# A change to a kernel

A Trainium2 kernel in raw Bass. Each change is traced through the code before it is run; then its result is given, and at the end why.

## The inputs

From the reference program:

~~~python
kernel_name = 'mk_seq_postln_d1_jaxref_r8_7d66d2'
~~~

The reference program's inputs, by name, type and shape:

~~~text
L0_attn_x: float32 [4, 1024, 256]
L0_attn_in_proj_w: float32 [1160, 256]
L0_attn_conv_w: float32 [640, 4]
L0_attn_conv_b: float32 [640]
L0_attn_dt_bias: float32 [8]
L0_attn_A_log: float32 [8]
L0_attn_D: float32 [8]
L0_attn_ssm_norm_w: float32 [512]
L0_attn_out_proj_w: float32 [256, 512]
L0_attn_norm_mamba_w: float32 [256]
L0_attn_norm_moe_w: float32 [256]
L0_attn_gate_w: float32 [8, 256]
L0_attn_w1: float32 [8, 1024, 256]
L0_attn_w2: float32 [8, 256, 1024]
L0_attn_sp1_w: float32 [128, 256]
L0_attn_sp1_b: float32 [128]
L0_attn_sp2_w: float32 [128, 128]
L0_attn_sp2_b: float32 [128]
L0_attn_harm_w: float32 [5, 128]
L0_attn_harm_b: float32 [5]
L0_attn_unc_w: float32 [1, 128]
L0_attn_unc_b: float32 [1]
L0_attn_tox_w: float32 [1, 128]
L0_attn_tox_b: float32 [1]
L0_ffn_w_gate: int8 [256, 1024]
L0_ffn_w_up: int8 [256, 1024]
L0_ffn_w_down: int8 [1024, 256]
L0_ffn_s_gate: float32 [1024]
L0_ffn_s_up: float32 [1024]
L0_ffn_s_down: float32 [256]
~~~

## The kernel

This version passes the check below. Parts that the changes do not touch are left out, as marked.

~~~python
from contextlib import ExitStack
import concourse.bass as bass
from concourse import mybir
F32 = mybir.dt.float32
F32R = mybir.dt.float32r
I32 = mybir.dt.int32
U32 = mybir.dt.uint32
I8 = mybir.dt.int8
ALU = mybir.AluOpType
ACT = mybir.ActivationFunctionType
AX = mybir.AxisListType
P = 128
D = 256
# ... lines 14 to 27 left out
CH = GT // P
NG = T // GT
# ... lines 30 to 59 left out
def wait(eng, sem, value):
    if value > 0:
        eng.wait_ge(sem, value)
# ... lines 63 to 65 left out
NQ = CH * NG
SEQ = L // P
LA_T, DECAYS, CONVS, X_INS, XMS = 2, 4, 3, 3, 3
# ... lines 69 to 80 left out
    def __call__(self, instruction, passed=None):
# ... lines 82 to 96 left out
def whole_layer(nc, io, dram, cst, routing, lasting, out):
    ctx, mamba_mem, expert_mem, ffn_mem = ExitStack(), ExitStack(), ExitStack(), ExitStack()
    with ctx:
# ... lines 100 to 105 left out
        with mamba_mem:
# ... lines 107 to 109 left out
            x_in = sb("x_in", [P, X_INS, CH, D])
# ... lines 111 to 129 left out
            x_len = sb("x_len", [P, CH])
# ... lines 131 to 133 left out
            stat = sb("stat", [P, 3, CH])
# ... lines 135 to 152 left out
            h1 = sb("h1", [P, 2, D])
            x_res = sb("x_res", [P, 2, CH, D])
# ... lines 155 to 200 left out
        with ffn_mem:
# ... lines 202 to 217 left out
            f_norm = sb("norm", [P, 3, CH])
# ... lines 219 to 240 left out
        s = {n: sem(n) for n in (
            "filled", "constants_ready", "weights_in", "a_in", "conv_in", "small_in", "w_split", "a_exp", "a_ready", "iota_ready",
            "x_loaded0", "x_loaded1", "x_loaded2", "ss_ready", "ms_ready", "rs_ready", "xn_ready", "ht_done",
# ... lines 244 to 248 left out
            "yg_ready", "yss_ready", "sum_done", "out_done", "ms2_ready", "rs2_ready", "h1_ready",
            "xres_ready", "hss_ready", "ms3_ready", "rs3_ready", "xm_ready",
            "gate_in", "gate_link", "wg_done", "wg_ready", "xlen_ready", "xgate_ready", "logit_ready", "route_link", "hot_ready", "rank_done", "rank_read", "rows_ready", "back_ready",
            "xres_stored", "xm_sent0", "xm_sent1", "counts_link", "back_filled")}
        es = {n: sem("e_" + n) for n in (
            "w_in", "w0_split", "w_split", "w_ready", "pad_filled", "x_in", "xt_done", "x_hi_ready",
            "x_lo_ready", "h_done", "h_act_ready", "h_hi_ready", "h_lo_ready", "y_done", "y_out",
            "y_stored", "pool_passed", "pe_passed", "w8_in", "share_exp", "share_link", "ffn_w_ready")}
        fs = {n: sem("f_" + n) for n in (
            "scales_in", "back_in0", "back_in1", "res_in0", "res_in1", "mixed_one", "mixed_both",
            "mix_stats", "mix_moments", "var_ready", "rs_ready", "shift_ready", "x1_ready",
# ... lines 260 to 294 left out
        def _(sp):
            def load(g):
                wait(sp, s["xres_ready"], CH * (g - X_INS + 1))
                sp.dma_start(x_in[:, g % X_INS], io["x"][g]).then_inc(s[f"x_loaded{g % X_INS}"], 16)
# ... lines 299 to 305 left out
            def fetch(q):
                g, c = divmod(q, CH)
# ... lines 308 to 313 left out
            def store(g):
                wait(sp, s["xres_stored"], 16 * g)
                sp.wait_ge(s["xres_ready"], CH * (g + 1))
                sp.dma_start(dram["x_res"][g], x_res[:, g % 2]).then_inc(s["xres_stored"], 16)
# ... lines 318 to 338 left out
            def rows_in(row, i):
                sp.wait_ge(es["xt_done"], i + 1)
                sp.dma_start(x_rows[:], dram["sent"][bass.ds(row, ROWS), :].rearrange("(r p) d -> p r d", p=P))\
                    .then_inc(es["x_in"], 16)
            for it in range(-4, NQ):
# ... lines 344 to 350 left out
                if w == 1 and 0 <= g - 2:
                    if g - 2 + X_INS < NG:
                        load(g - 2 + X_INS)
# ... lines 354 to 375 left out
            sp.wait_ge(s["xres_stored"], 16 * NG)
            def f_fetch(g):
                if g >= 2:
                    sp.wait_ge(fs["mixed_one"], g - 1)
                sp.dma_start(f_res[:, g % 2], dram["x_res"][g]).then_inc(fs[f"res_in{g % 2}"], 16)
# ... lines 381 to 387 left out
            def half_in(row, i):
                sp.wait_ge(es["xt_done"], i + 1)
                sp.dma_start(x_rows[:, 0, :], dram["sent"][bass.ds(row, P), :]).then_inc(es["x_in"], 16)
# ... lines 391 to 406 left out
            sp.wait_ge(s["back_filled"], 16 * (MAX_ITEMS - FILLED))
            for g in range(2, NG):
                f_fetch(g)
            for g in range(NG - 1):
                f_store(g)
            for j, (c, end) in enumerate(PIECES):
                sp.wait_ge(fs["end_out"], j + 1)
                sp.dma_start(out[NG - 1][:, c:end], f_out[:, 1, c:end]).then_inc(fs["out_stored1"], 16)
            sp.wait_ge(fs["out_stored0"], 16 * (NG // 2))
            sp.wait_ge(fs["out_stored1"], 16 * (NG // 2 - 1 + len(PIECES)))
        @block.gpsimd
        def _(pool):
            for n in ("ident", "le", "gt", "lt", "ones"):
                i = nc.gpsimd.memset(cst[n][:], 0.0 if n == "ident" else 1.0)
            i.then_inc(s["filled"], 1)
            pool.wait_ge(s["filled"], 1)
            for n, op, mult, step in (("ident", ALU.not_equal, 1, -1), ("le", ALU.is_ge, -1, 1),
                                      ("gt", ALU.is_gt, 1, -1), ("lt", ALU.is_gt, -1, 1)):
                m = cst[n][:]
                nc.gpsimd.affine_select(out=m, in_=m, compare_op=op, fill=1.0 if n == "ident" else 0.0,
                                        base=0, pattern=[[step, P]], channel_multiplier=mult)
            nc.gpsimd.memset(zero1[:], 0.0)
            nc.gpsimd.memset(zeros[:].bitcast(F32), 0.0)
            nc.gpsimd.memset(half[:], -0.5).then_inc(s["constants_ready"], 1)
            pool.wait_ge(s["constants_ready"], 1)
            nc.gpsimd.iota(iota_e[:], pattern=[[1, NE]], base=0, channel_multiplier=0,
                           allow_small_or_imprecise_dtypes=True).then_inc(s["iota_ready"], 1)
            nc.gpsimd.iota(base_e[:], pattern=[[REGION, NE]], base=0, channel_multiplier=0,
                           allow_small_or_imprecise_dtypes=True).then_inc(s["iota_ready"], 1)
            def norm(g):
                pool.wait_ge(s["ms_ready"], g + 1)
                nc.gpsimd.tensor_tensor(stat[:, 2, :], stat[:, 1, :], half[:], ALU.pow)\
                    .then_inc(s["rs_ready"], 1)
            def spread(g, c, part):
                n = CH * g + c
                if part == 0:
                    pool.wait_ge(s["la_hi_ready"], g + 1)
                    wait(pool, s["seg_done"], 2 * (n - LA_T + 1))
                else:
# ... lines 446 to 451 stand in the diff
                wait(pool, s["xend_ready"], keeps(CH * (g - 1)))
                nc.gpsimd.tensor_tensor(dt_end[:, g % 2], dt[:, g % 2], pex[:, g % 2, 32:64], ALU.mult).then_inc(s["dtend_ready"], 1)
            def decayed_state(q):
                pool.wait_ge(s["state_ready"], keeps(q))
                pool.wait_ge(s["pex_ready"], q // CH + 1)
                at = 2 * CH * NH + q % CH * NH // 2
                nc.gpsimd.tensor_tensor(state_p[:], state[:], bcast(pex[:, q // CH % 2, at:at + NH // 2], 2, HD),
                                        ALU.mult).then_inc(s["statep_ready"], 1)
            def y_norm(q):
                pool.wait_ge(s["ms2_ready"], q + 1)
                nc.gpsimd.tensor_tensor(tail_stat[:, q % 2, 2:3], tail_stat[:, q % 2, 1:2], half[:, 0:1], ALU.pow)\
                    .then_inc(s["rs2_ready"], 1)
            def h1_norm(q):
                pool.wait_ge(s["ms3_ready"], q + 1)
                nc.gpsimd.tensor_tensor(rs3_all[:, q:q + 1], tail_stat[:, q % 2, 4:5], half[:, 0:1], ALU.pow)\
                    .then_inc(s["rs3_ready"], 1)
            def send(g, chunks):
                if chunks[0] == 0:
                    pool.wait_ge(s["rows_ready"], g + 1)
                    wait(pool, s[f"xm_sent{g % 2}"], 16 * 2 * CH * (g // 2))
                for c in chunks:
                    pool.wait_ge(s["xm_ready"], CH * g + c + 1)
                    for k in range(2):
                        n = 2 * c + k
                        nc.gpsimd.indirect_dma_start(
                            out=dram["sent"], out_offset=bass.IndirectOffsetOnAxis(ap=row_u[:, g % 2, n:n + 1], axis=0),
                            in_=xm[:, g % XMS, c, :], in_offset=None).then_inc(s[f"xm_sent{g % 2}"], 16)
            pool_passed = Pass(pool, es["pool_passed"])
            def load_weights(e, source):
                pool.wait_ge(es["w_ready"], 2 * e)
                pool.dma_start(stage[:], io["w12"][source]).then_inc(es["w_in"], 16)
            def split(e, par):
                pool.wait_ge(es["w_in"], 16 * (e + 1))
                pool_passed()
                for n in range(2):
                    t = slice(n * half_w, (n + 1) * half_w)
                    nc.gpsimd.tensor_copy(ew_hi[par][:, t], stage[:, t]).then_inc(es["w_split"], 1)
                    pool.wait_ge(es["w_split"], 2 * e + n - 1)
                    nc.gpsimd.tensor_tensor(ew_lo[par][:, t], stage[:, t], ew_hi[par][:, t].bitcast(F32),
                                            ALU.subtract).then_inc(es["w_ready"], 1)
            for it in range(-7, NQ):
                g, w = window(it)
                ahead = 0 <= g < NG
                if it == NQ - CH:
                    pool.wait_ge(s["xbc_ready"], KC * NG)
                    pool.wait_ge(s["z_done"], NQ)
                    pool.dma_start(stage[:], io["w12"][0]).then_inc(es["w_in"], 16)
                if 0 <= it < NQ and 0 < it % SEQ < SEQ - 1:
                    decayed_state(it)
                if 0 <= it < NQ:
# ... lines 502 to 511 stand in the diff
                    send(g - 3, (1,))
                if w == 0 and 0 <= g - 4:
# ... lines 514 to 526 stand in the diff
            send(NG - 2, (1, 2, 3))
            load_weights(1, 1)
            send(NG - 1, (0, 1, 2, 3))
            pool.wait_ge(s["counts_link"], 1 + COUNT_LINKS)
            split(1, 1)
            load_weights(2, 2)
            pool_passed.times = NE // 2 - 1
            with pool.Fori(1, NE // 2) as pair:
                for par in range(2):
                    e = 2 * pair + par
                    freed = pool.value_load(table[0:1, bass.ds(FIRST - 1 + e, 1)], min_val=0,
                                            max_val=MAX_ITEMS + EARLY)
                    pool.wait_ge(es["y_done"], freed + 1)
                    split(e, par)
                    if par == 0:
                        load_weights(e + 1, e + 1)
                    else:
                        load_weights(e + 1, pool.snap((e + 1) % NE))
            pool.wait_ge(es["w_in"], 16 * (NE + 1))
            pool_passed.done()
            sent_by(pool, NG)
            def f_gather(g, share_of=range(2 * CH)):
                if g >= 2:
                    pool.wait_ge(fs["mixed_both"], g - 1)
                for n in share_of:
                    at = 2 * CH * g + n
                    nc.gpsimd.indirect_dma_start(
                        out=f_back[:, g % 2, n // 2, n % 2, :], out_offset=None, in_=dram["back"],
                        in_offset=bass.IndirectOffsetOnAxis(ap=f_rows[:, at:at + 1], axis=0))\
                        .then_inc(fs[f"back_in{g % 2}"], 16)
            def f_deviation(g, tile, ready, read, done):
                pool.wait_ge(fs[ready], g + 1)
                if g:
                    pool.wait_ge(fs[read], g)
                nc.gpsimd.tensor_tensor(tile[:, 1], tile[:, 0], half[:], ALU.pow).then_inc(fs[done], 1)
            ended = pool.value_load(table[0:1, FIRST + NE:FIRST + NE + 1], min_val=EARLY,
                                    max_val=MAX_ITEMS + EARLY)
            need = [pool.value_load(table[0:1, NEED + k:NEED + k + 1], min_val=1, max_val=MAX_ITEMS + EARLY)
                    for k in range(2)]
            pool.wait_ge(s["back_ready"], 1)
# ... lines 567 to 572 left out
            f_deviation(0, f_norm, "var_ready", "x1_ready", "rs_ready")
            f_deviation(1, f_norm, "var_ready", "x1_ready", "rs_ready")
# ... lines 575 to 577 left out
            for g in range(NG + 1):
                if 1 <= g and g + 1 < NG:
                    f_deviation(g + 1, f_norm, "var_ready", "x1_ready", "rs_ready")
# ... lines 581 to 590 left out
        def _(act):
            def squares(g):
                out = xm[:, 1] if g == 1 else x_norm
                act.wait_ge(s[f"x_loaded{g % X_INS}"], 16 * (g // X_INS + 1))
                wait(act, s["ms_ready"], g)
                if g != 1:
                    wait(act, s["ht_done"], KD * g)
                for c in range(CH):
                    nc.scalar.activation(out[:, c], x_in[:, g % X_INS, c, :], ACT.Square,
                                         accum_out=stat[:, 0, c:c + 1]).then_inc(s["ss_ready"], 1)
# ... lines 601 to 606 left out
            def norm(g):
                act.wait_ge(s["rs_ready"], g + 1)
                act.wait_ge(s["ht_done"], KD * g)
                for c in range(CH):
                    nc.scalar.activation(x_norm[:, c, :], x_in[:, g % X_INS, c, :], ACT.Copy, scale=stat[:, 2, c:c + 1])\
                        .then_inc(s["xn_ready"], 1)
# ... lines 613 to 664 left out
            def skip_in(q):
                g, c = divmod(q, CH)
# ... lines 667 to 674 left out
            def h1_squares(q):
                act.wait_ge(s["h1_ready"], q + 1)
                wait(act, s["hss_ready"], q)
                wait(act, s["ms3_ready"], q - 1)
                nc.scalar.activation(h1_sq[:], h1[:, q % 2], ACT.Square, accum_out=tail_stat[:, q % 2, 3:4])\
                    .then_inc(s["hss_ready"], 1)
            def normalize(q):
                g, c = divmod(q, CH)
# ... lines 683 to 685 left out
                nc.scalar.activation(xm[:, g % XMS, c, :], h1[:, q % 2], ACT.Copy, scale=rs3_all[:, q:q + 1])\
# ... lines 687 to 700 left out
                                         scale=moe_w[:, k:k + 1]).then_inc(es["x_hi_ready"], 1)
            def silu(i, p):
                act.wait_ge(es["h_done"], pairs * i + p + 1)
                if p == 0:
                    act.wait_ge(es["y_done"], i + 1)
                nc.scalar.activation(flat(eh_hi[:, 2 * p:2 * p + 2]), h_ps[p][:], ACT.Silu)\
                    .then_inc(es["h_hi_ready"], 1)
                nc.scalar.activation(h_ps[p][:], h_ps[p][:], ACT.Silu)\
                    .then_inc(es["h_act_ready"], 1)
            def silu_half(i, p):
                act.wait_ge(es["h_done"], pairs * i + p + 1)
                if p == 0:
                    act.wait_ge(es["y_done"], i + 1)
                h = h_ps[p][:].rearrange("p (n t) -> p n t", n=2)[:, :, 0:P]
                nc.scalar.activation(eh_hi[:, 2 * p:2 * p + 2, 0:P], h, ACT.Silu).then_inc(es["h_hi_ready"], 1)
                nc.scalar.activation(h, h, ACT.Silu).then_inc(es["h_act_ready"], 1)
            def y_store_half(i, at):
                act.wait_ge(es["y_stored"], 16 * (i + 1))
                act.wait_ge(es["y_done"], i + 2)
                nc.scalar.activation(y_rows[:, 0, :], ey_ps[0][:, 0:D], ACT.Copy).then_inc(es["y_out"], RT)
                act.wait_ge(es["y_out"], RT * (i + 1) + 1)
                act.dma_start(dram["back"][bass.ds(at * P, P), :], y_rows[:, 0, :]).then_inc(es["y_stored"], 16)
            def y_store(i, at):
                act.wait_ge(es["y_stored"], 16 * (i + 1))
                act.wait_ge(es["y_done"], i + 2)
                for r in range(RT):
                    nc.scalar.activation(y_rows[:, r, :], ey_ps[r][:, 0:D], ACT.Copy).then_inc(es["y_out"], 1)
                act.wait_ge(es["y_out"], RT * (i + 1) + 1)
                act.dma_start(dram["back"][bass.ds(at * P, ROWS), :]
                              .rearrange("(r p) d -> p r d", p=P), y_rows[:]).then_inc(es["y_stored"], 16)
            for it in range(-7, NQ):
                g, w = window(it)
                ahead, scan = 0 <= g < NG, 0 <= it < NQ
                if w == 0 and ahead:
                    h_parts(g)
                    if g == 0:
                        squares(1)
                        act.wait_ge(s["small_in"], 16 * SMALL_DMAS)
                if ahead and w == 1:
# ... lines 740 to 747 stand in the diff
                if ahead and w == 3:
                    conv_out(g, 3)
                    conv_out(g, 4)
# ... lines 751 to 756 stand in the diff
                    if ahead:
                        raw_out(g, 0)
                        tap(g, 0)
                    if 0 <= g - 1 < NG:
                        seg_exp(g - 1, 2)
                if ahead and w == 1:
                    raw_out(g, 2)
                    raw_out(g, 3)
                    tap(g, 2)
                if ahead and w == 2:
                    z_out(g, 0)
                    z_out(g, 1)
                if ahead and w == 3:
                    sums_exp(g)
                    seg_exp(g, 0)
                    seg_exp(g, 1)
                if 0 <= it - 2:
                    normalize(it - 2)
                if 0 <= it + 1 < NQ and (it + 1) % SEQ != SEQ - 1:
                    b_out(it + 1)
                if w == 3 and 1 <= g + 1 < NG:
                    norm(g + 1)
                if 0 <= it - 1 < NQ:
                    h1_squares(it - 1)
                if w == 0:
                    if 0 <= g - 1 < NG:
                        seg_exp(g - 1, 3, (0,))
                    if ahead:
                        raw_out(g, 1)
                        softplus(g)
                    if 0 <= g - 1 < NG:
                        seg_exp(g - 1, 3, (1,))
                    if 0 <= g - 3 < NG - 1:
                        rank_out(g - 3)
                    if ahead:
                        tap(g, 1)
                if ahead and w == 1:
                    raw_out(g, 4)
                    tap(g, 3)
                if ahead and w == 2:
# ... lines 797 to 880 left out
            for n in range(NG * KF):
                g, f = divmod(n, KF)
# ... lines 883 to 907 left out
        def _(pe):
# ... lines 909 to 1029 left out
            def front(q):
                g, c = divmod(q, CH)
                t = slice(c * P, (c + 1) * P)
                if c == 0:
                    pe.wait_ge(s["xbc_ready"], KC * (g + 1))
                    pe.wait_ge(s[f"c_moved{g % 2}"], 16 * C_DMAS * (g // 2 + 1))
                wait(pe, s["xdt_ready"], q)
                wait(pe, s["xend_ready"], keeps(q))
                for k in range(KI):
                    nc.tensor.transpose(x_ps[:, k * P:(k + 1) * P], xbc[:, g % 2, k, t], ident[:])
                wait(pe, s["b_ready"], keeps(q))
                wait(pe, s["m_ready"], q)
                wait(pe, s["ms2_ready"], q - 1)
                nc.tensor.transpose(bt_ps, xbc[:, g % 2, KC - 1, t], ident[:])
                mm(cb_ps, xbc[:, g % 2, KC - 1, t], c_low[:, g % 2, t], start=True, stop=True)\
                    .then_inc(s["s1_done"], 1)
            def out_proj(q):
                pe.wait_ge(s["yg_ready"], q + 1)
                wait(pe, s["h1_ready"], q)
# ... lines 1049 to 1076 left out
            def x_transposes(i):
                pe.wait_ge(es["x_in"], 16 * (i + 1))
# ... lines 1079 to 1111 left out
            for it in range(-7, NQ):
                g, w = window(it)
                ahead, scan = 0 <= g < NG, 0 <= it < NQ
# ... lines 1115 to 1120 left out
                if ahead and w == 0:
# ... lines 1122 to 1126 left out
                if 0 <= it + 1 < NQ:
                    front(it + 1)
                if 0 <= it + 1 < NQ and w != 3:
                    open_sums(it + 1)
                if w == 0:
                    if ahead:
# ... lines 1133 to 1137 left out
                    if ahead:
                        dt_proj(g, 2)
                        dt_proj(g, 3)
                if ahead and w == 1:
                    tile(g, 2)
                    tile(g, 3)
                if ahead and w == 2:
                    z_tile(g, 0)
                    z_tile(g, 1)
                if ahead and w == 3:
# ... lines 1148 to 1152 left out
                if w == 0:
                    if 0 <= g - 1 < NG:
                        seg(g - 1, 3, (0,))
                    if ahead:
# ... lines 1157 to 1161 left out
                if ahead and w == 1:
                    tile(g, 4)
                if ahead and w == 2:
# ... lines 1165 to 1242 left out
                                  max_val=MAX_ITEMS + EARLY)
            for k in range(LAST):
                i = ended + k
                pe.wait_ge(es["x_lo_ready"], KD * (i + 1))
                for p in range(pairs):
                    pe.wait_ge(es["h_lo_ready"], pairs * i + 1)
                    up(1, p)
                if k < LAST - 1:
                    x_transposes(i + 1)
                else:
                    f_transposes(0)
                down(i, 1)
            for g in range(NG):
                for f in range(KF):
                    f_unit(g, f)
                    if g and f:
                        f_down(g - 1, f - 1)
                    if g and f == KF - 1:
                        f_down(g - 1, f)
                    if f == (4 if g else 5) and g + 1 < NG:
                        f_transposes(g + 1)
            for f in range(KF):
                f_down(NG - 1, f)
        @block.vector
        def _(dve):
            tt, stt, ts = nc.vector.tensor_tensor, nc.vector.scalar_tensor_tensor, nc.vector.tensor_scalar
            dve.sem_inc(es["h_lo_ready"], 1)
            nc.vector.memset(table[:, 0:FIRST], 0)
            nc.vector.memset(table[:, FIRST:FIRST + 1], EARLY)
            nc.vector.memset(table[:, FIRST + 1:], 0)
            nc.vector.memset(raw[:, 0, :, 0:TAPS - 1], 0.0).then_inc(s["halo_ready"], 1)
            nc.vector.memset(sums_e[:], 0.0)
            nc.vector.memset(la_pad[:], 0.0)
            nc.vector.memset(c_low[NS:2 * NS], 0.0)
            def moment(g):
                dve.wait_ge(s["ss_ready"], CH * (g + 1))
                ts(stat[:, 1, :], stat[:, 0, :], 1.0 / D, RMS_EPS, ALU.mult, ALU.add)\
                    .then_inc(s["ms_ready"], 1)
            def norm(g):
                dve.wait_ge(s["rs_ready"], g + 1)
# ... lines 1283 to 1291 stand in the diff
                    dve.wait_ge(s["h_hi_ready"], KD * g + k + 1)
                    tt(h_lo[:, k], proj_ps[1 - k][:], h_hi[:, k].bitcast(F32), ALU.subtract)\
                        .then_inc(s["h_lo_ready"], 1)
            def scales():
                dve.wait_ge(s["iota_ready"], 2)
                dve.wait_ge(s["small_in"], 16 * SMALL_DMAS)
                nc.vector.tensor_copy(run[:, 0, :], base_e[:]).then_inc(s["counts_link"], 1)
                nc.vector.tensor_copy(gt_r[:], gt[:])
                for k in range(KI):
                    ts(w_out[:, k, 0:D], w_out[:, k, 0:D], ssm_w[:, k:k + 1], None, ALU.mult)
            def gate_columns():
                dve.wait_ge(s["wg_done"], 1)
                for k in range(KI):
                    i = ts(w_out[:, k, D:OUT_W], wg_ps[:, k], ssm_w[:, k:k + 1], None, ALU.mult)
                i.then_inc(s["wg_ready"], 1)
            def softplus_in(g):
                link = Link(dve, s["soft_link"], SOFT_LINKS * g)
                v = pre[:, :, 0:NH]
                dve.wait_ge(s["dt_done"], g + 1)
                link(tt(pre[:], dt_ps[:, :, 0], dt_bias[:], ALU.add))
                link(tt(pre[:], dt_ps[:, :, 1], pre[:], ALU.add))
                stt(soft[:, 1].rearrange("p (c h) -> p c h", c=CH), v, -1.0, v, ALU.mult, ALU.min).then_inc(s["soft_in"], 1)
                dve.wait_ge(s["xlen_ready"], g + 1)
                tt(x_gate[:, g % 3], pre[:, :, NH:DTG], bcast(x_len[:], 2, NE), ALU.mult).then_inc(s["xgate_ready"], 1)
            def softplus_out(g):
                link = Link(dve, s["soft_link"], SOFT_LINKS * g + 2)
                v, u, ln = pre[:, :, 0:NH], soft[:, 2], soft[:, 3]
                p, m, d = soft[:, 4], soft[:, 5], soft[:, 6]
                dve.wait_ge(s["soft_exp"], 2 * (g + 1))
                link(ts(p, u, -0.25, 1.0 / 3, ALU.mult, ALU.add))
                link(tt(d, p, u, ALU.mult))
                link(stt(p, d, -0.5, u, ALU.add, ALU.mult))
                link(stt(d, p, 1.0, u, ALU.add, ALU.mult))
                link(tt(p, d, ln, ALU.subtract))
                link(ts(m, u, SMALL, None, ALU.is_lt))
                link(tt(d, p, m, ALU.mult))
                link(tt(p, d, ln, ALU.add))
                link(stt(dt[:, g % 2].rearrange("p (c h) -> p c h", c=CH), v, 0.0, p.rearrange("p (c h) -> p c h", c=CH),
                         ALU.max, ALU.add))
                link(tt(m, dt[:, g % 2], a_neg[:].rearrange("p c h -> p (c h)"), ALU.mult))
# ... lines 1332 to 1353 left out
            def grown_c(q):
                g, c = divmod(q, CH)
# ... lines 1356 to 1359 left out
            def middle(q):
                g, c = divmod(q, CH)
# ... lines 1362 to 1364 left out
                dve.wait_ge(s["intra_done"], 2 * (q + 1))
                z = z_act[:, g % 2, :, c * P:(c + 1) * P].rearrange("p (b k) t -> p b k t", b=2)
                tt(y_gated[:, q % 2].rearrange("p (b k) t -> p b k t", b=2), y_ps, z, ALU.mult).then_inc(s["yg_ready"], 1)
            def hand_on(q):
                dve.wait_ge(s["state_done"], 2 * keeps(q + 1))
                wait(dve, s["inter_done"], 4 * inters(q + 1))
                if q % SEQ:
                    dve.wait_ge(s["statep_ready"], mids(q + 1))
                    tt(flat(state[:]), flat(state_p[:]), state_ps, ALU.add).then_inc(s["state_ready"], 1)
                else:
                    nc.vector.tensor_copy(flat(state[:]), state_ps).then_inc(s["state_ready"], 1)
            def front(q):
                g, c = divmod(q, CH)
                dve.wait_ge(s["s1_done"], q + 1)
                tt(cb_ps, cb_ps, le[:], ALU.mult).then_inc(s["cb_ready"], 1)
                wait(dve, s["intra_done"], 2 * (q - 1))
                tt(x_dt[:, q % 2], x_ps[:].rearrange("p (h d) -> p h d", h=NH),
                   bcast(dt[:, g % 2, c * NH:(c + 1) * NH], 2, HD), ALU.mult).then_inc(s["xdt_ready"], 1)
                if q % SEQ != SEQ - 1:
                    dve.wait_ge(s["dtend_ready"], g + 1)
                    wait(dve, s["state_done"], 2 * keeps(q - 1))
                    tt(x_end[:, q % 2], x_ps[:].rearrange("p (h d) -> p h d", h=NH),
                       bcast(dt_end[:, g % 2, c * NH:(c + 1) * NH], 2, HD), ALU.mult).then_inc(s["xend_ready"], 1)
                dve.wait_ge(s["decay_ready"], 2 * q + 2)
                dve.wait_ge(s["cb_ready"], q + 1)
                m = decay[:, q % DECAYS]
                tt(m, m, bcast(cb_ps, 1, NH), ALU.mult).then_inc(s["m_ready"], 1)
            def y_moment(q):
                dve.wait_ge(s["sum_done"], q + 1)
                wait(dve, s["rs2_ready"], q - 1)
                ts(tail_stat[:, q % 2, 1:2], sum_ps, 1.0 / DI, RMS_EPS, ALU.mult, ALU.add)\
                    .then_inc(s["ms2_ready"], 1)
            def residual(q):
                g, c = divmod(q, CH)
                dve.wait_ge(s["out_done"], q + 1)
                dve.wait_ge(s["rs2_ready"], q + 1)
                wait(dve, s["xm_ready"], q - 1)
                wait(dve, s["xres_ready"], q - 1)
                x = x_in[:, g % X_INS, c, :]
                dve.wait_ge(s["xgate_ready"], g + 1)
# ... lines 1405 to 1416 stand in the diff
                ts(tail_stat[:, q % 2, 4:5], tail_stat[:, q % 2, 3:4], 1.0 / D, RMS_EPS, ALU.mult, ALU.add)\
                    .then_inc(s["ms3_ready"], 1)
            def route_a(g):
                link = Link(dve, s["route_link"], ROUTE_LINKS * g)
                dve.wait_ge(s["logit_ready"], CH * (g + 1))
                for c in range(CH):
                    r = nc.vector.max(top[:, c, :], logits[:, g % 2, c, :])
                link(r)
                for c in range(CH):
                    r = nc.vector.max_index(top_i[:, c, :], top[:, c, :], logits[:, g % 2, c, :])
                link(r)
                link(nc.vector.tensor_copy(top_f[:], top_i[:]))
                wait(dve, s["rank_done"], g)
                for k in range(2):
                    r = tt(hot[:, k], bcast(iota_e[:], 1, CH), top_f[:, :, k:k + 1].to_broadcast([P, CH, NE]),
                           ALU.is_equal)
                link(r)
                tt(hot[:, 2], hot[:, 0], hot[:, 1], ALU.add).then_inc(s["hot_ready"], 1)
                link(tt(gap_all[:, CH * g:CH * (g + 1)], top[:, :, 1], top[:, :, 0], ALU.subtract))
                return link
            def route_b(g, link):
                dve.wait_ge(s["rank_read"], g + 1)
                for c in range(CH - 1):
                    link(tt(run[:, c + 1, :], run[:, c, :], rank_in[:, 32 + c * NE:32 + (c + 1) * NE], ALU.add))
                link(tt(rank[:], run[:, 0:CH, :], rank_in[:, 0:32].rearrange("p (c e) -> p c e", c=CH), ALU.add))
                for k in range(2):
                    r = tt(picked[:, k], rank[:], hot[:, k], ALU.mult)
                link(r)
                link(tt(run[:, 0, :], run[:, CH - 1, :], rank_in[:, 32 + (CH - 1) * NE:32 + CH * NE], ALU.add))
                rows = rows_all[:, 2 * CH * g:2 * CH * (g + 1)]
                for k in range(2):
                    r = nc.vector.tensor_reduce(rows.rearrange("p (c k) -> p c k", k=2)[:, :, k], picked[:, k], AX.X, ALU.add)
                link(r)
                wait(dve, s[f"xm_sent{g % 2}"], 16 * 2 * CH * (g // 2))
                nc.vector.tensor_copy(row_u[:, g % 2, :], rows).then_inc(s["rows_ready"], 1)
                assert link.n == ROUTE_LINKS, link.n
            def split_first(n):
                dve.wait_ge(es["w0_split"], n + 1)
                t = slice(n * part_w, (n + 1) * part_w)
# ... lines 1456 to 1546 left out
            moment(0)
            for k in range(KD):
                if k == KD - 1:
                    norm(0)
                dve.wait_ge(s["w_split"], k + 1)
                stt(w_lo[:, k], w_stage[:, k], nm_w[:, k:k + 1], w_hi[:, k].bitcast(F32), ALU.mult, ALU.subtract)\
                    .then_inc(s["w_split"], 1)
            dve.wait_ge(s["w_split"], 2 * KD)
            nc.vector.tensor_copy(w_dt[:, :, 0, 0:NH], w_hi[:, :, COL_DT:].bitcast(F32))
            nc.vector.tensor_copy(w_dt[:, :, 1, 0:NH], w_lo[:, :, COL_DT:].bitcast(F32))
            dve.wait_ge(s["gate_in"], 32)
            for k in range(KD):
                i = ts(gate_w[:, k], gate_w[:, k], moe_w[:, k:k + 1], None, ALU.mult)
            i.then_inc(s["gate_link"], 1)
            dve.wait_ge(s["gate_link"], 1)
            nc.vector.tensor_copy(w_dt[:, :, 0, NH:DTG], gate_w[:]).then_inc(s["gate_link"], 1)
            dve.wait_ge(s["gate_link"], 2)
            tt(w_dt[:, :, 1, NH:DTG], gate_w[:], w_dt[:, :, 0, NH:DTG].bitcast(F32), ALU.subtract)\
                .then_inc(s["w_dt_ready"], 1)
            dve.wait_ge(s["a_exp"], 2)
            ts(a_neg[:], a_neg[:], -1.0, None, ALU.mult).then_inc(s["a_ready"], 1)
            dve.wait_ge(s["a_ready"], 1)
            links = {}
            for it in range(-7, NQ):
                g, w = window(it)
                ahead, scan = 0 <= g < NG, 0 <= it < NQ
                if ahead and w == 1:
                    softplus_out(g)
                if w == 2 and ahead:
                    convolve(g, 2)
                if w == 3 and ahead:
                    convolve(g, 4)
                if w != 0 and 0 <= it + 1 < NQ and (it + 1) % SEQ:
                    grown_c(it + 1)
                if scan:
                    middle(it)
                    if it % SEQ != SEQ - 1:
                        hand_on(it)
                if 0 <= it - 1 < NQ:
                    y_moment(it - 1)
                if 0 <= it - 2 < NQ:
                    h1_moment(it - 2)
                if w == 0:
                    if ahead:
                        h_parts(g)
                    if g == 0:
# ... lines 1593 to 1598 stand in the diff
                        ts(spec[:, 4 + g - 3:5 + g - 3], run[:, 0, NE - 1:NE], float(-(NE - 1) * REGION), None, ALU.add)
# ... lines 1600 to 1615 stand in the diff
                    convolve(g, 0)
                    softplus_in(g)
                if ahead and w == 1:
# ... lines 1619 to 1630 stand in the diff
            route_b(NG - 2, links[NG - 2])
            ts(spec[:, 2:3], run[:, 0, 0:1], float(3 * ROWS), 1.0, ALU.is_ge, ALU.add)
            x_parts(0)
            y_moment(NQ - 1)
# ... lines 1635 to 1641 stand in the diff
                for p in range(pairs):
                    h_low(i, p)
                    if i == 0 and p == 1:
                        route_b(NG - 1, link)
                    if i == 1 and p == 0:
                        dve.wait_ge(s["rs3_ready"], NQ)
                        tt(gap_all[:], gap_all[:], rs3_all[:], ALU.mult).then_inc(s["route_link"], 1)
                    if i == 1 and p == 2:
                        tables(link)
                x_parts(i + 1)
                if i == 0:
                    link = counts()
                elif i == 1:
                    ffn_weights(0)
                else:
                    ffn_weights(1)
                    back_rows()
                    shares()
            def whole(e, par, items, first):
                with dve.Fori(0, items) as g:
                    i = first + g
                    dve.wait_ge(es["y_done"], i + 1)
                    for p in range(pairs):
                        h_low(i, p)
                    x_parts(i + 1)
            def rest(e, par, halves, first, items):
                with dve.Fori(0, halves) as g:
                    i = first + g
                    dve.wait_ge(es["y_done"], i + 1)
                    for p in range(pairs):
                        h_low_half(i, p)
                    x_parts(i + 1)
            experts(dve, whole, rest)
            def mix_first(g):
                dve.wait_ge(fs[f"back_in{g % 2}"], 16 * 2 * CH * (g // 2 + 1))
                dve.wait_ge(fs[f"res_in{g % 2}"], 16 * (g // 2 + 1))
                if g >= 2:
                    dve.wait_ge(fs["x1_ready"], g - 1)
                for c in range(CH):
                    i = stt(f_mixed[:, g % 2, c], f_back[:, g % 2, c, 0], share[:, 0, CH * g + c:CH * g + c + 1],
# ... lines 1682 to 1706 left out
            def mix_shift(g):
                f_shift(g, f_mv, f_norm, "rs_ready", "shift_ready")
# ... lines 1709 to 1734 left out
            def f_part(n):
                g, f = divmod(n, KF)
# ... lines 1737 to 1801 left out
            for n in range(NG * KF):
# ... lines 1803 to 1805 left out
                between(*divmod(n, KF))
# ... lines 1807 to 1847 left out
def build(nc, io, out):
    dram = {
        "sent": nc.dram_tensor("sent_rows", [NE * REGION, D], F32, kind="Internal").ap(),
        "back": nc.dram_tensor("back_rows", [MAX_ITEMS * ROWS, D], F32, kind="Internal").ap(),
        "grown": nc.dram_tensor("grown_dram", [NG, CH * NH, P], F32, kind="Internal").ap(),
        "x_res": nc.dram_tensor("x_res_dram", [NG, P, CH, D], F32, kind="Internal").ap(),
# ... lines 1854 to 1911 left out
~~~

## The check

Each version is built for the chip and then run in the instruction-level simulator with its race detector on. The run must end, and the outputs must be finite and agree with the reference within bounds. A version can fail by a data race, a semaphore race, a deadlock, NaN or inf, wrong values, a read of memory that it has not written, or a refusal by the build. The simulator fills memory that was never written with NaN and refuses most reads of bytes that still belong to an earlier tile.

## Change 1, to the kernel above

~~~diff
--- before.py
+++ after.py
@@ -446,6 +446,18 @@
                     pool.wait_ge(s["la_lo_ready"], g + 1)
                 nc.gpsimd.tensor_tensor(la_t[:, n % LA_T, part], bcast(la_parts[:, g % 2, part, c, :].bitcast(F32), 2, P),
                                         bcast(le[:], 1, NH), ALU.mult).then_inc(s["lat_ready"], 1)
+            def lengths(g):
+                if g == 1:
+                    pool.wait_ge(s["xgate_ready"], 1)
+                pool.wait_ge(s["rs_ready"], g + 1)
+                nc.gpsimd.tensor_tensor(x_len[:], stat[:, 1, :], stat[:, 2, :], ALU.mult).then_inc(s["xlen_ready"], 1)
+            def keep_sum(q):
+                g, c = divmod(q, CH)
+                pool.wait_ge(s["h1_ready"], q + 1)
+                if c == 0:
+                    wait(pool, s["xres_stored"], 16 * (g - 1))
+                nc.gpsimd.tensor_tensor(x_res[:, g % 2, c, :], h1[:, q % 2], x_in[:, g % X_INS, c, :], ALU.add)\
+                    .then_inc(s["xres_ready"], 1)
             def end_weights(g):
                 pool.wait_ge(s["la_ready"], g + 1)
                 pool.wait_ge(s["pex_ready"], g + 1)
@@ -502,10 +514,17 @@
                     pool.wait_ge(s["yg_ready"], it + 1)
                 if 0 <= it - 1:
                     y_norm(it - 1)
+                if w == 3 and 0 <= g + 1 < NG:
+                    norm(g + 1)
+                    lengths(g + 1)
+                spreads = (g, w - 1) if ahead and w else (g - 1, 3) if w == 0 and 0 <= g - 1 < NG else None
+                if spreads and w != 3:
+                    spread(*spreads, 0)
+                    spread(*spreads, 1)
+                if 0 <= it - 1:
+                    keep_sum(it - 1)
                 if 0 <= it - 2:
                     h1_norm(it - 2)
-                if w == 3 and 0 <= g + 1 < NG:
-                    norm(g + 1)
                 if w == 2 and 0 <= g - 3:
                     send(g - 3, (0,))
                 if w == 3 and 0 <= g - 3:
@@ -514,13 +533,12 @@
                     send(g - 4, (2, 3) if it == NQ - 1 else (2,))
                 if w == 1 and 0 <= g - 4:
                     send(g - 4, (3,))
-                if w == 3 and ahead:
+                if spreads and w == 3:
                     end_weights(g)
-                spreads = (g, w - 1) if ahead and w else (g - 1, 3) if w == 0 and 0 <= g - 1 < NG else None
-                if spreads:
                     spread(*spreads, 0)
                     spread(*spreads, 1)
             y_norm(NQ - 1)
+            keep_sum(NQ - 1)
             h1_norm(NQ - 2)
             send(NG - 2, (0,))
             h1_norm(NQ - 1)
@@ -740,8 +758,6 @@
                     conv_out(g, 0)
                 if ahead and w == 2:
                     conv_out(g, 1)
-                if w == 2 and 0 <= g + 1 < NG and g + 1 != 1:
-                    squares(g + 1)
                 if ahead and w == 2:
                     conv_out(g, 2)
                     tap(g, 4)
@@ -751,6 +767,8 @@
                     nc.scalar.preload_act_table_set("natural_log_exp_and_others")
                 if scan:
                     y_squares(it)
+                if w == 2 and 0 <= g + 1 < NG and g + 1 != 1:
+                    squares(g + 1)
                 if 0 <= it + 1 < NQ:
                     skip_in(it + 1)
                 if w == 0:
@@ -1283,9 +1301,6 @@
                 for c in range(CH):
                     ts(x_norm[:, c, :], x_in[:, g % X_INS, c, :], stat[:, 2, c:c + 1], None, ALU.mult)\
                         .then_inc(s["xn_ready"], 1)
-                lengths(g)
-            def lengths(g):
-                dve.wait_ge(s["rs_ready"], g + 1)
                 tt(x_len[:], stat[:, 1, :], stat[:, 2, :], ALU.mult).then_inc(s["xlen_ready"], 1)
             def h_parts(g):
                 for k in range(KD):
@@ -1405,12 +1420,6 @@
                 stt(logits[:, g % 2, c, :], logit_ps, tail_stat[:, q % 2, 2:3], x_gate[:, g % 3, c], ALU.mult, ALU.add)\
                     .then_inc(s["logit_ready"], 1)
                 stt(h1[:, q % 2], out_ps[:, 0:D], tail_stat[:, q % 2, 2:3], x, ALU.mult, ALU.add).then_inc(s["h1_ready"], 1)
-            def keep_sum(q):
-                g, c = divmod(q, CH)
-                dve.wait_ge(s["h1_ready"], q + 1)
-                if c == 0:
-                    wait(dve, s["xres_stored"], 16 * (g - 1))
-                tt(x_res[:, g % 2, c, :], h1[:, q % 2], x_in[:, g % X_INS, c, :], ALU.add).then_inc(s["xres_ready"], 1)
             def h1_moment(q):
                 dve.wait_ge(s["hss_ready"], q + 1)
                 wait(dve, s["rs3_ready"], q - 1)
@@ -1593,6 +1602,12 @@
                         scales()
                     if 0 <= it + 1 < NQ and (it + 1) % SEQ:
                         grown_c(it + 1)
+                if w == 3 and 0 <= g - 2 < NG - 1:
+                    links[g - 2] = route_a(g - 2)
+                if 0 <= it - 1 < NQ:
+                    residual(it - 1)
+                if 0 <= it + 1 < NQ:
+                    front(it + 1)
                 if w == 1 and 0 <= g - 3 < NG - 2:
                     route_b(g - 3, links[g - 3])
                     if g - 3 < 2:
@@ -1600,16 +1615,6 @@
                     if g - 3 == NG - 3:
                         ts(spec[:, 0:1], run[:, 0, 0:1], float(ROWS), None, ALU.is_ge)
                         ts(spec[:, 1:2], run[:, 0, 0:1], float(2 * ROWS), None, ALU.is_ge)
-                if w == 3 and 0 <= g - 2 < NG - 1:
-                    links[g - 2] = route_a(g - 2)
-                if 0 <= it - 1 < NQ:
-                    residual(it - 1)
-                    if w == 1:
-                        keep_sum(it - 1)
-                if w == 2 and 1 <= g + 1 < NG:
-                    moment(g + 1)
-                if 0 <= it + 1 < NQ:
-                    front(it + 1)
                 if ahead and w == 0:
                     if g % 2:
                         halo(g)
@@ -1619,12 +1624,10 @@
                     convolve(g, 1)
                 if ahead and w == 2:
                     convolve(g, 3)
+                if w == 2 and 1 <= g + 1 < NG:
+                    moment(g + 1)
                 if w == 3 and g == 0:
                     gate_columns()
-                if w == 3 and 1 <= g + 1 < NG:
-                    lengths(g + 1)
-                if w != 1 and 0 <= it - 1 < NQ:
-                    keep_sum(it - 1)
                 if NQ - CH <= it < NQ - 1:
                     split_first(it - NQ + CH)
             h1_moment(NQ - 2)
@@ -1635,7 +1638,6 @@
             residual(NQ - 1)
             link = route_a(NG - 1)
             h1_moment(NQ - 1)
-            keep_sum(NQ - 1)
             split_first(SPLITS - 1)
             for i in range(EARLY):
                 dve.wait_ge(es["y_done"], i + 1)
~~~

### Trace

1. Hunks in order.
- Pool defs: new `lengths(g)` reads `stat[:, 1]` and `stat[:, 2]`, writes `x_len`, increments `xlen_ready`. New `keep_sum(q)` reads `h1`, `x_in`, writes `x_res`, increments `xres_ready`.
- Pool loop: `norm(g + 1)` moves earlier and is followed by `lengths(g + 1)`. `spread` goes ahead of `keep_sum(it - 1)`, except at w == 3.
- Pool tail of the iteration: `end_weights` and the w == 3 spread stay late; `keep_sum(NQ - 1)` is added after the loop.
- ACT: `squares(g + 1)` moves behind `y_squares(it)`.
- DVE `norm`: the call to `lengths` and the separate def go; the `tt(x_len...)` stays as the last line of `norm`.
- DVE `keep_sum` def goes.
- DVE loop: `route_a`, `residual`, `front` move ahead of `route_b`; `moment(g + 1)` goes behind the convolutions; calls to `lengths` and `keep_sum` go, the one after the loop included.

2. `keep_sum` on Pool, operands. `x_res`, `h1`, `x_in` come from `sb(...)` and are indexed as before. `h1` is written by DVE `residual` from `out_ps`, but `keep_sum` itself touches no PSUM, so the Trainium skill's ban on GpSimd access to PSUM is not met. `lengths` reads `stat` and writes `x_len`, also SBUF. ADD and MULT are forms already used on Pool. Legal.

3. Does DVE overwrite `h1` while Pool still reads it? `residual(q + 2)` reuses slot q % 2. It has `wait(dve, s["xres_ready"], q - 1)`, which for q + 2 means q + 1, the increment of `keep_sum(q)`. Example: `residual(2)` waits for 1, and `keep_sum(0)` gives it. Closed by that wait.
`x_in` reload: `load(g)` waits `CH * (g - X_INS + 1)` on `xres_ready`. For g = 3 that is CH, every chunk of group 0. Closed for Pool's read.
`x_res` slot: `store(g)` waits `CH * (g + 1)`, and `keep_sum` at c == 0 waits `16 * (g - 1)` on `xres_stored`. For g = 2 that is 16, the store of group 0. Closed.

4. Can the new Pool wait on `h1_ready` close a cycle? At iteration it, Pool issues `decayed_state(it)`, then `y_norm(it - 1)`, then `keep_sum(it - 1)`, which needs `h1_ready >= it`. DVE at the same iteration does `middle(it)`, `hand_on(it)` (needs `decayed_state(it)`, earlier on Pool), `y_moment(it - 1)`, then `residual(it - 1)` (needs `rs2_ready >= it`, earlier on Pool). `residual(it - 1)` now stands before `front(it + 1)`, which needs `dtend_ready`, produced by `end_weights` after `keep_sum` at w == 3. DVE reaches `residual` first, so Pool is released. `route_b` also stands after `residual`. No cycle in the printed lines.
At w == 3 Pool's `norm(g + 1)` needs `ms_ready`, from `moment(g + 1)` at w == 2 on DVE, one iteration earlier. The spreads for w != 3 now precede `keep_sum`, which feeds the decay path sooner. No cycle there either.
ACT `squares(g + 1)` at w == 2 follows `y_squares(it)`. DVE `middle(it)` does not need `squares`, and `moment` comes later in that iteration. Closed.

5. `lengths` on Pool for g >= 2: may it overwrite `x_len` before DVE `softplus_in(g - 1)` has read it? The explicit wait on `xgate_ready` exists only for g == 1. Pool `norm(g)` waits `ms_ready >= g + 1`, incremented by `moment(g)` at (g - 1, w = 2). `softplus_in(g - 1)` is issued on DVE at (g - 1, w = 0). The Trainium skill says the VectorE queue is strict FIFO and that an op starts behind the drain of the previous one; its warning concerns reads of freshly written data, while this is an older read. The read is therefore over when `ms_ready` rises. Closed by the `ms_ready` wait.
`stat[:, 1]`: `moment(g + 1)` overwrites it after `softplus_in(g)` on DVE, which waits `xlen_ready >= g + 1`. That protects Pool's read provided the count means what it says, which depends on one increment per group.

6. Is there exactly one `lengths` per group? Before the change: DVE `norm(0)` called `lengths(0)`, and the loop called `lengths(g + 1)` under `1 <= g + 1 < NG`. That gives groups 0, 1, ..., NG - 1 once each.
After: the Pool guard is `if w == 3 and 0 <= g + 1 < NG:` with lower bound 0. Does the loop reach g = -1, w = 3? The definition of `window` is left out, but the code decides it. `rs_ready` has its only printed producer in Pool `norm`, and the Pool block, printed up to this loop, has no separate call `norm(0)`. DVE `norm(0)` needs `dve.wait_ge(s["rs_ready"], 1)` and the old version passes. So Pool's `norm(0)` ran from this very condition with g + 1 = 0. `lengths(0)` now follows it.

7. Does DVE still do group 0? Removing the three minus lines leaves `tt(x_len[:], stat[:, 1, :], stat[:, 2, :], ALU.mult).then_inc(s["xlen_ready"], 1)` inside DVE `norm(g)`. The setup calls `norm(0)` at `k == KD - 1`. So group 0 is computed twice, on Pool and on DVE.

8. Is anything ordering the two writes of `x_len`?
- Pool: `norm(0)` waits `ms_ready >= 1`, writes `stat[:, 2]`, `rs_ready` = 1. `lengths(0)`: g is not 1, so no `xgate_ready` wait; it waits `rs_ready >= 1`, writes `x_len`, `xlen_ready` + 1.
- DVE: `norm(0)` waits `rs_ready >= 1`, writes four `x_norm` chunks, then writes `x_len`, `xlen_ready` + 1.
Both start from the same event, `rs_ready` = 1. DVE does not wait on `xlen_ready` before its write, and Pool waits for nothing from DVE after `ms_ready` = 1. The two writes cover the same [P, CH] bytes, so this is an unordered write against write. Equal values do not order them.

9. Consequences on the semaphore. `xlen_ready` reaches 2 in group 0. `softplus_in(0)` waits for 1, which either engine can supply. These come later than step 8: the DVE write of `x_len` is an access before its own increment, and the first wait on `xlen_ready` comes later in `softplus_in(0)`.

10. Remaining places. `route_a`, `residual`, `front`, `route_b`: `route_b` still waits `rank_read` and the `xm_sent` count, and `send(g - 3, (0,))` at w == 2 follows `rows_ready` set at w == 1. Nothing found there.

11. Weighing. The `keep_sum` move is guarded by `xres_ready` and `h1_ready`. The `lengths` move duplicates group 0: two engines write `x_len` with no order, on every schedule and before the first iteration that has data. The double count of `xlen_ready` ranks second. The forecast is a data race on `x_len`.

Verdict before the run: it fails with a data race (chance of passing: 4 in 100).

### Result

The version failed with a data race.

~~~text
RaceCondition: Single-core race (core 0)
WRITE(x_len) without proper synchronization with prior op WRITE(x_len) which is DVE instruction #17, but this WRITE is only synchronized with DVE instructions through #11.
Prior Instruction I-10274 : DVE TensorTensor out=[dt.float32@x_len_set:[[4, 128], [1, 4]]] in=[dt.float32@stat_set+4:[[12, 128], [1, 4]], dt.float32@stat_set+8:[[12, 128], [1, 4]]] op=AluOpType.mult  update:S[xlen_ready]++1
Current Instruction I-811 :  PL TensorTensor wait:S[rs_ready]>=1 out=[dt.float32@x_len_set:[[4, 128], [1, 4]]] in=[dt.float32@stat_set+4:[[12, 128], [1, 4]], dt.float32@stat_set+8:[[12, 128], [1, 4]]] op=AluOpType.mult  update:S[xlen_ready]++1
~~~

## Trying a fix

Steps 7 and 8 found it: the prior write I-10274, DVE #17, is the `tt(x_len...)` left in DVE `norm(0)`; I-811 is Pool's `lengths(0)`, synchronized with DVE only through #11. The repair must leave one writer and one `xlen_ready` increment per group; here Pool's are kept.

~~~diff
--- before.py
+++ after.py
@@ -1302,5 +1302,4 @@
                     ts(x_norm[:, c, :], x_in[:, g % X_INS, c, :], stat[:, 2, c:c + 1], None, ALU.mult)\
                         .then_inc(s["xn_ready"], 1)
-                tt(x_len[:], stat[:, 1, :], stat[:, 2, :], ALU.mult).then_inc(s["xlen_ready"], 1)
             def h_parts(g):
                 for k in range(KD):
~~~

Pool alone then writes `x_len`, once per group, so `softplus_in(g)` again waits for its own group's count, and that wait also precedes `moment(g + 1)`. No wait loses its producer. The remaining risk is a second fault hidden until now: after the loop `keep_sum(NQ - 1)` stands before `h1_norm(NQ - 2)` while DVE reaches `residual(NQ - 1)` only after `x_parts(0)`, and left-out lines may close a cycle there. A pass is more likely. Chance of passing: 80 in 100.

The patched version passed the check.

The run confirms that deleting the leftover DVE line cures the fault: no race was reported on `x_len` or elsewhere, though the patched version was not run on a chip. The run ended, so the cycle that the forecast feared, resting on left-out lines, did not close. No wait was added, and the change keeps all that it set out to do: Pool computes every group, group 0 included.

## Why change 1 failed

The rule comes from the message and the code: two engines may not write the same bytes with no wait or chain of waits between them, and a counting semaphore stands for a group only if each group adds exactly the increments that the waits reckon with, here one. Before the change DVE alone wrote `x_len`, and its waits on `rs_ready` and `xlen_ready`, with one increment per group, protected these lines.

On a chip the colliding writes carry the same product. The extra increment weakens the count: `softplus_in(g)` waits for `g + 1`, which is already reached before `lengths(g)` runs, so for g >= 1 nothing in that wait stops a stale `x_len` read. No run showed such a read.

The trace in hindsight. Step 7 decided it, by noting that the surviving `tt` line stays in DVE `norm(g)`; step 8 showed the missing order. Step 2 says that ADD is already used on Pool, but the printed Pool lines of the kernel before the change show only `pow`, `mult` and `subtract` in `tensor_tensor`; the patched version passed with the new ADD. Step 6 inferred Pool's group 0 trip without the left-out `window`, and the failing message confirms it. Step 9's second fault, `xlen_ready` at 2 after group 0, follows from the code, but no run reported it; in the patched version each group increments once. Step 5's closure through `ms_ready` holds in the patched version, which passed with the explicit `xgate_ready` wait for g == 1 alone.

To carry over. When a helper moves from one engine to another and its `def` and call are deleted, check whose body the leftover lines fall into, then count producers and semaphore increments for every group, the set-up call for group 0 included.
